# A change to a kernel

A Trainium2 kernel in raw Bass. Each change is traced through the code before it is run; then its result is given, and at the end why.

## The inputs

From the reference program:

~~~python
kernel_name = 'mk_seq_postln_d2_jaxref_r4_6f1f05'
~~~

The reference program's inputs, by name, type and shape:

~~~text
L0_attn_x: float32 [1, 2048, 512]
L0_attn_Wq: float32 [512, 512]
L0_attn_Wk: float32 [512, 512]
L0_attn_Wv: float32 [512, 512]
L0_attn_Wo: float32 [512, 512]
L0_attn_lq1: float32 [16]
L0_attn_lk1: float32 [16]
L0_attn_lq2: float32 [16]
L0_attn_lk2: float32 [16]
L0_ffn_G: float32 [512, 8]
L0_ffn_gate_w: float32 [8, 64, 512]
L0_ffn_up_w: float32 [8, 64, 512]
L0_ffn_down_w: float32 [8, 512, 64]
L0_ffn_lora_A: float32 [8, 16, 512]
L0_ffn_lora_B: float32 [8, 512, 16]
L1_attn_W_in: float32 [8512, 512]
L1_attn_conv_w: float32 [4352, 1, 4]
L1_attn_conv_b: float32 [4352]
L1_attn_dt_bias: float32 [64]
L1_attn_A_log: float32 [64]
L1_attn_D_param: float32 [64]
L1_attn_norm_w: float32 [4096]
L1_attn_W_out: float32 [512, 4096]
L1_ffn_w_gate: int8 [512, 2048]
L1_ffn_w_up: int8 [512, 2048]
L1_ffn_w_down: int8 [2048, 512]
L1_ffn_s_gate: float32 [2048]
L1_ffn_s_up: float32 [2048]
L1_ffn_s_down: float32 [512]
~~~

## The kernel

This version passes the check below. Parts that the changes do not touch are left out, as marked.

~~~python
import math
from contextlib import ExitStack
import concourse.bass as bass
from concourse import mybir
F32 = mybir.dt.float32
F32R = mybir.dt.float32r
BF16 = mybir.dt.bfloat16
ALU = mybir.AluOpType
ACT = mybir.ActivationFunctionType
AX = mybir.AxisListType
ds = bass.ds
P = 128
T = 2048
E = 512
TT = T // P
EK = E // P
CHUNK = 512
NCH = T // CHUNK
LN_EPS = 1e-5
NEG = -3.0e38
HD = 16
PAIRS = 16
VD = 2 * HD
LAMBDA_INIT = 0.8 - 0.6 * math.exp(-0.3 * 12)
def constants(nc, g):
    made = g.sem("constants_made")
    with nc.Block() as block:
        @block.gpsimd
        def _(pool):
# ... lines 30 to 42 stand in the diff
    pe.matmul(out, lh, rl, start=False, stop=False)
    return pe.matmul(out, lh, rh, start=False, stop=stop)
def qkv(nc, g, xT, Wq, Wk, Wv, QD, KD):
    with ExitStack() as ctx:
        sb = lambda name, shape, dt=F32: ctx.enter_context(nc.sbuf_tensor(name, shape, dt))
# ... lines 48 to 50 left out
        xraw = sb("xraw", [P, 2, T])
        NS = 4
        sh = sb("qk_high", [P, NS, CHUNK], F32R)
        sl = sb("qk_low", [P, NS, CHUNK], F32R)
        ps = [ctx.enter_context(nc.psum_tensor(f"qkv_ps{i}", [P, CHUNK], F32)) for i in range(8)]
# ... lines 56 to 59 left out
        prod, high, low = g.sem("qk_prod"), g.sem("qk_high"), g.sem("qk_low")
        out = [g.sem(f"qk_out{i}") for i in range(NS)]
        v_prod, v_done = g.sem("v_prod"), g.sem("v_done")
        outs = [(w, m, c) for c in range(NCH) for w in range(2) for m in range(EK)]
        with nc.Block() as block:
            @block.sync
            def _(sp):
# ... lines 67 to 74 left out
                for n, (w, m, c) in enumerate(outs):
                    sp.wait_ge(low, n + 1)
                    for part, s in enumerate((sh, sl)):
# ... lines 78 to 101 left out
            def _(dve):
                for w in range(3):
                    dve.wait_ge(w_high, w + 1)
                    dve.tensor_tensor(wl[w][:, :, :], wraw[w][:, :, :], wh[w][:, :, :].bitcast(F32),
                                      ALU.subtract).then_inc(w_low, 1)
                    if w < 2:
                        for k in range(2 * w, 2 * w + 2):
                            dve.wait_ge(x_high, k + 1)
                            dve.tensor_tensor(g.xl[:, k, :], xraw[:, k % 2, :], g.xh[:, k, :].bitcast(F32),
                                              ALU.subtract).then_inc(x_low, 1)
                for n, (w, m, c) in enumerate(outs):
                    dve.wait_ge(high, n + 1)
                    dve.scalar_tensor_tensor(out=sl[:, n % NS, :], in0=ps[n % 8][:, :], scalar=(HD ** -0.5, 1.0)[w],
                                             in1=sh[:, n % NS, :].bitcast(F32), op0=ALU.mult,
                                             op1=ALU.subtract).then_inc(low, 1)
            @block.tensor
            def _(pe):
                pe.wait_ge(w_low, 2)
                pe.wait_ge(x_low, EK)
                for n, (w, m, c) in enumerate(outs):
                    if n >= 8:
                        pe.wait_ge(low, n - 7)
                    for k in range(EK):
                        mm = product3(pe, ps[n % 8][:, :],
                                      (wh[w][:, k, m * P:(m + 1) * P], wl[w][:, k, m * P:(m + 1) * P]),
                                      (g.xh[:, k, c * CHUNK:(c + 1) * CHUNK], g.xl[:, k, c * CHUNK:(c + 1) * CHUNK]),
# ... lines 128 to 130 left out
                for i in range(TT):
                    if i < 8:
                        pe.wait_ge(low, len(outs) - 7 + i)
                    else:
                        pe.wait_ge(v_done, i - 7)
                    for k in range(EK):
                        mm = product3(pe, ps[i % 8][:, :],
                                      (g.xh[:, k, i * P:(i + 1) * P], g.xl[:, k, i * P:(i + 1) * P]),
                                      (wh[2][:, k, :], wl[2][:, k, :]), start=(k == 0), stop=(k == EK - 1))
# ... lines 140 to 299 stand in the diff
                dve.wait_ge(lam, 2)
                for n in range(2):
                    dve.tensor_reduce(le[:, n:n + 1], lp[:, n, :], AX.X, ALU.add).then_inc(lam_sum, 1)
                dve.wait_ge(lam_exp, 1)
                dve.tensor_tensor(le[:, 0:1], le[:, 3:4], le[:, 2:3], ALU.subtract).then_inc(lam, 1)
# ... lines 305 to 349 stand in the diff
    w_high, w_low = g.sem(f"sw_{what}_high"), g.sem(f"sw_{what}_low")
    with nc.Block() as block:
        @block.sync
        def _(sp):
            for n, (src, raw, hi, lo) in enumerate(items):
                if n >= 2:
                    sp.wait_ge(w_low, n - 1)
                sp.dma_start(raw, src).then_inc(w_in[n % 2], 16)
        @block.scalar
        def _(act):
            for n, (src, raw, hi, lo) in enumerate(items):
                act.wait_ge(w_in[n % 2], 16 * (n // 2 + 1))
                act.activation(hi, raw, ACT.Copy).then_inc(w_high, 1)
        @block.vector
        def _(dve):
            for n, (src, raw, hi, lo) in enumerate(items):
                dve.wait_ge(w_high, n + 1)
                dve.tensor_tensor(lo, raw, hi.bitcast(F32), ALU.subtract).then_inc(w_low, 1)
def rms_norm(nc, g, A):
    with ExitStack() as ctx:
        sb = lambda name, shape, dt=F32: ctx.enter_context(nc.sbuf_tensor(name, shape, dt))
# ... lines 371 to 374 left out
        with nc.Block() as block:
            @block.scalar
            def _(act):
                for i in range(TT):
                    if i >= 2:
                        act.wait_ge(summed, i - 1)
                    act.activation(sq[:, i % 2, :], A[:, i, :], ACT.Square).then_inc(squared, 1)
                act.wait_ge(biased, 1)
                act.activation(ms[:, :, :], ms[:, :, :], ACT.Sqrt).then_inc(rooted, 1)
# ... lines 384 to 398 left out
def turn(nc, g, X, xh, xl, mv=None):
    tag = g.tag()
    with ExitStack() as ctx:
        rstd = ctx.enter_context(nc.sbuf_tensor(f"rstd{tag}", [P, TT], F32))
        tp = [ctx.enter_context(nc.psum_tensor(f"turn{tag}_{b}", [P, EK, P], F32)) for b in range(LOADB)]
        eps, root, inv, normed = (g.sem(f"{n}{tag}") for n in ("ln_eps", "ln_root", "ln_inv", "ln_normed"))
        turned, high, low = (g.sem(f"{n}{tag}") for n in ("turned", "turn_high", "turn_low"))
        with nc.Block() as block:
            @block.scalar
            def _(act):
                if mv is not None:
                    act.wait_ge(eps, 1)
                    act.activation(rstd[:, :], rstd[:, :], ACT.Sqrt).then_inc(root, 1)
                for i in range(TT):
                    act.wait_ge(turned, i + 1)
                    act.activation(xh[:, :, i * P:(i + 1) * P], tp[i % LOADB][:, :, :], ACT.Copy).then_inc(high, 1)
# ... lines 415 to 451 left out
            def _(sp):
                for i in range(TT):
                    if i >= NB:
                        sp.wait_ge(added, i - NB + 1)
                    sp.dma_start(xin[:, i % NB, :], x_dram[i * P:(i + 1) * P, :]).then_inc(x_in[i % NB], 16)
            @block.tensor
            def _(pe):
                for i in range(TT):
                    if i >= NB:
                        pe.wait_ge(added, i - NB + 1)
                    for k in range(EK):
                        mm = product3(pe, ps[i % NB][:, :], (ah[:, k, i * P:(i + 1) * P], al[:, k, i * P:(i + 1) * P]),
                                      (wh[:, k, :], wl[:, k, :]), start=(k == 0), stop=(k == EK - 1))
                    mm.then_inc(done, 1)
# ... lines 466 to 475 left out
EX = 8
# ... lines 477 to 479 left out
def moe(nc, g, X, xh, xl, W, mv):
    AR = EX * RANK + EX
    with ExitStack() as ctx:
        sb = lambda name, shape, dt=F32: ctx.enter_context(nc.sbuf_tensor(name, shape, dt))
# ... lines 484 to 491 left out
        with ExitStack() as inner:
            ps = [inner.enter_context(nc.psum_tensor(f"moe_ar{b}", [P, AR], F32)) for b in range(4)]
            made, prod, read_l, read_r = g.sem("moe_made"), g.sem("moe_prod"), g.sem("moe_read_l"), g.sem("moe_read_r")
            step, exped = g.sem("moe_step"), g.sem("moe_exped")
            with nc.Block() as block:
                @block.gpsimd
                def _(pool):
                    pool.memset(lower[:, :, :], 1.0).then_inc(made, 1)
                    pool.wait_ge(made, 1)
                    pool.affine_select(out=lower[:, :, :], in_=lower[:, :, :], compare_op=ALU.is_gt, fill=0.0, base=0,
                                       pattern=[[1, EX], [-1, EX]], channel_multiplier=0).then_inc(made, 1)
                @block.tensor
                def _(pe):
                    for i in range(TT):
                        if i >= 4:
                            pe.wait_ge(read_r, i - 3)
                        for k in range(EK):
                            mm = product3(pe, ps[i % 4][:, :], (xh[:, k, i * P:(i + 1) * P], xl[:, k, i * P:(i + 1) * P]),
                                          (W["first"][0][:, k, :], W["first"][1][:, k, :]), start=(k == 0), stop=(k == EK - 1))
                        mm.then_inc(prod, 1)
                @block.scalar
                def _(act):
                    for i in range(TT):
                        act.wait_ge(prod, i + 1)
                        act.activation(lr[:, i, :], ps[i % 4][:, 0:EX * RANK], ACT.Copy).then_inc(read_l, 1)
                    act.wait_ge(step, 2)
                    act.activation(ex[:, :, :], ex[:, :, :], ACT.Exp).then_inc(exped, 1)
# ... lines 519 to 557 left out
        pb = lambda n, s: ctx.enter_context(nc.psum_tensor(n, s, F32))
# ... lines 559 to 561 left out
        turned, high, low, down = g.sem("moe_turned"), g.sem("moe_high"), g.sem("moe_low"), g.sem("moe_down")
# ... lines 563 to 644 left out
    return tuple(ctx.enter_context(nc.sbuf_tensor(f"{name}_{s}", shape, F32R)) for s in ("high", "low"))
NH = 64
# ... lines 647 to 649 left out
TAPS = 4
CL = P
XO, BO, DTO = DI, 2 * DI, 2 * DI + 2 * NS
GH = 4
GROUPS = NH // GH
# ... lines 655 to 660 left out
def scan_inputs(nc, g, xh, xl, W, ch, dt_bias, A_log, D):
    with ExitStack() as ctx:
        sb = lambda name, shape, dt=F32: ctx.enter_context(nc.sbuf_tensor(name, shape, dt))
# ... lines 664 to 667 left out
        bias = sb("si_bias", [P, NH])
# ... lines 669 to 677 left out
                def _(sp):
                    sp.dma_start(bias[:, :], dt_bias.partition_broadcast(P)).then_inc(vec_in, 16)
                    sp.dma_start(eA[:, :], A_log.partition_broadcast(P)).then_inc(vec_in, 16)
# ... lines 681 to 732 left out
        step, exped = g.sem("si_step"), g.sem("si_exped")
# ... lines 734 to 736 left out
            def _(act):
                act.wait_ge(step, 2)
                act.activation(u, u, ACT.Exp, scale=-1.0).then_inc(exped, 1)
# ... lines 740 to 763 left out
        upto, after, ones = sb("si_upto", [P, P]), sb("si_after", [P, P]), sb("si_ones", [P, P])
        made, summed, sexp, copied = g.sem("si_made"), g.sem("si_summed"), g.sem("si_sexp"), g.sem("si_copied")
# ... lines 766 to 779 left out
                def _(pe):
                    pe.wait_ge(made, 5)
                    for q, m in enumerate((upto, after, ones)):
                        for hf in range(HALVES):
                            pe.matmul(ps[2 * q + hf][:, :, :], m[:, :], dA[:, hf * HC:(hf + 1) * HC, :],
                                      start=True, stop=True).then_inc(summed, 1)
                @block.scalar
                def _(act):
                    for q in range(3):
                        for hf in range(HALVES):
                            act.wait_ge(summed, 2 * q + hf + 1)
                            act.activation(sm[:, :, hf, q + 1, :, :],
                                           ps[2 * q + hf][:, :, :].rearrange("p c (g h) -> p g c h", h=GH), ACT.Exp).then_inc(sexp, 1)
                @block.vector
                def _(dve):
                    for hf in range(HALVES):
                        dve.tensor_copy(sm[:, :, hf, 0, :, :],
                                        z[:, hf * HC:(hf + 1) * HC, :].rearrange("p c (g h) -> p g c h", h=GH)).then_inc(copied, 1)
                @block.sync
                def _(sp):
                    sp.wait_ge(sexp, 6)
                    sp.wait_ge(copied, 2)
                    sp.dma_start(D["small"], sm[:, :, :, :, :, :].rearrange("p g f k c h -> p (g f k c h)")).then_inc(stored, 16)
                    sp.dma_start(D["C"], CT).then_inc(stored, 16)
                    sp.wait_ge(stored, 32)
# ... lines 805 to 873 left out
def scan_half(nc, g, hf, S, D, Wg, WoT, tables, hist, ssq_dram, acc_dram):
    NBK = HT // CHUNK
    CB4 = CHUNK // CL
    first = hf * GROUPS
    with ExitStack() as ctx:
        sb = lambda name, shape, dt=F32: ctx.enter_context(nc.sbuf_tensor(f"{name}_{hf}", shape, dt))
        pb = lambda name, shape: ctx.enter_context(nc.psum_tensor(f"{name}_{hf}", shape, F32))
# ... lines 881 to 918 left out
        with nc.Block() as block:
# ... lines 920 to 1151 left out
            def _(dve):
                def conv(G, blk, j):
# ... lines 1154 to 1166 left out
                    for tap in range(TAPS):
                        src = xr[j][blk][:, tap:tap + CHUNK]
# ... lines 1169 to 1172 left out
                        else:
                            dve.wait_ge(S["conv_step"], n + 1 + tap)
                            last = tap == TAPS - 1
# ... lines 1176 to 1184 left out
                with dve.Fori(first, first + GROUPS) as G:
                    for s in range(-1, SLOTS):
# ... lines 1187 to 1223 left out
                        if s in (2, 4, 6, 8):
                            p = s // 2 - 1
                            blk, at = p // 2, (p % 2) * 2 * CL
# ... lines 1227 to 1242 left out
def scan_end(nc, g, X, x_dram, acc_dram, ssq_dram, mv):
    with ExitStack() as ctx:
        sb = lambda name, shape, dt=F32: ctx.enter_context(nc.sbuf_tensor(name, shape, dt))
# ... lines 1246 to 1251 left out
        made, summed, step, root = g.sem("se_made"), g.sem("se_summed"), g.sem("se_step"), g.sem("se_root")
# ... lines 1253 to 1255 left out
            def _(pool):
                pool.memset(ones[:, :], 1.0).then_inc(made, 1)
            @block.sync
            def _(sp):
                sp.dma_start(ssq[:, :], ssq_dram).then_inc(ss_in, 16)
                sp.dma_start(X[:, :, :], x_dram.rearrange("(i p) n -> p i n", p=P)).then_inc(x_in, 16)
                for i in range(TT):
                    if i >= 4:
                        sp.wait_ge(added, i - 3)
                    sp.dma_start(acc[:, i % 4, :], acc_dram[:, i, :]).then_inc(a_in[i % 4], 16)
            @block.tensor
            def _(pe):
                pe.wait_ge(made, 1)
                pe.wait_ge(ss_in, 16)
                for i in range(TT):
                    mm = pe.matmul(ps[:, i:i + 1], ssq[:, i * P:(i + 1) * P], ones[:, :], start=True, stop=True)
                mm.then_inc(summed, 1)
            @block.scalar
            def _(act):
                act.wait_ge(step, 1)
                act.activation(rstd[:, :], rstd[:, :], ACT.Sqrt).then_inc(root, 1)
# ... lines 1277 to 1293 left out
FT = FF // P
def ffn(nc, g, X, xT_dram, Wgate, Wup, Wdown, scales, s_down, st_all):
    with ExitStack() as ctx:
        sb = lambda name, shape, dt=F32: ctx.enter_context(nc.sbuf_tensor(name, shape, dt))
        pb = lambda name: ctx.enter_context(nc.psum_tensor(name, [P, CHUNK], F32))
# ... lines 1299 to 1312 left out
        gate, up, silu, fused, high, low = (g.sem("ff_" + n) for n in ("gate", "up", "silu", "fused", "high", "low"))
        down, scaled, added, stats, kept = (g.sem("ff_" + n) for n in ("down", "scaled", "added", "stats", "kept"))
        rows = [(W[k * P:(k + 1) * P, :], w[:, k, :]) for W, w in ((Wgate, wg), (Wup, wu)) for k in range(EK)]
# ... lines 1316 to 1318 left out
        ITER, PER = 2, 2 * FT
        with nc.Block() as block:
# ... lines 1321 to 1394 left out
            def _(dve):
# ... lines 1396 to 1399 left out
                with dve.Fori(0, ITER) as it:
                    for t in range(PER + 1):
# ... lines 1402 to 1410 left out
                        if t >= 1 and t % FT == 0:
                            b = t // FT - 1
                            dve.wait_ge(down, it * PER + t)
                            for i in range(4):
# ... lines 1415 to 1420 left out
                                dve.tensor_tensor(res[:, i % 2, :], row, tmp[:, :], ALU.add).then_inc(added, 1)
                                dve.wait_ge(added, n + 1)
                                dve.bn_stats(stt[:, i % 2, :], res[:, i % 2, :]).then_inc(stats, 1)
def norm_out(nc, g, X, st_all, out):
    with ExitStack() as ctx:
        mv = ctx.enter_context(nc.sbuf_tensor("no_mv", [P, TT, 2], F32))
        rstd = ctx.enter_context(nc.sbuf_tensor("no_rstd", [P, TT], F32))
        eps, root, inv, normed, stored = (g.sem("no_" + n) for n in ("eps", "root", "inv", "normed", "stored"))
        aggr = g.sem("no_aggr")
        with nc.Block() as block:
            @block.scalar
            def _(act):
                act.wait_ge(eps, 1)
                act.activation(rstd[:, :], rstd[:, :], ACT.Sqrt).then_inc(root, 1)
            @block.vector
            def _(dve):
# ... lines 1437 to 1439 left out
                dve.tensor_scalar(rstd[:, :], mv[:, :, 1], LN_EPS, None, ALU.add).then_inc(eps, 1)
                dve.wait_ge(root, 1)
                dve.reciprocal(rstd[:, :], rstd[:, :]).then_inc(inv, 1)
                dve.wait_ge(inv, 1)
                for i in range(TT):
                    dve.tensor_scalar(X[:, i, :], X[:, i, :], mv[:, i, 0:1], rstd[:, i:i + 1], ALU.subtract,
                                      ALU.mult).then_inc(normed, 1)
            @block.sync
            def _(sp):
                for i in range(0, TT, 2):
                    sp.wait_ge(normed, i + 2)
                    sp.dma_start(out[i * P:(i + 2) * P, :].rearrange("(i p) n -> p i n", p=P), X[:, i:i + 2, :]).then_inc(stored, 16)
                sp.wait_ge(stored, 16 * TT // 2)
class Shared:
    def __init__(self, nc, ctx):
        self.nc, self.ctx, self.turns, self.sems = nc, ctx, 0, []
# ... lines 1456 to 1461 stand in the diff
    def sem(self, name):
        self.sems.append(self.nc.alloc_semaphore(name=name))
        return self.sems[-1]
    def end_stage(self):
        self.nc.clear_and_free_semaphores(self.sems)
# ... lines 1467 to 1471 left out
def keep(nc, g, name, pairs):
    stored = g.sem("kept_" + name)
    with nc.Block() as block:
        @block.sync
        def _(sp):
            for src, dst in pairs:
                sp.dma_start(dst, src).then_inc(stored, 16)
            sp.wait_ge(stored, 16 * len(pairs))
def two_layers(nc, x, xT, Wq, Wk, Wv, Wo, lq1, lk1, lq2, lk2, first, gate, up, down, lora_b, scan_first, chan_table,
# ... lines 1481 to 1484 left out
    with ExitStack() as ctx:
        g = Shared(nc, ctx)
        QD, KD = dram("q_parts", [2, E, T]), dram("k_parts", [2, E, T])
        x2 = dram("x2", [T, E])
        D = dict(small=dram("scan_small", [P, GROUPS * HALVES * KINDS * HC * GH]), sums=dram("scan_sums", [3, NH, T], BF16),
                 B=dram("scan_B", [P, TT, NS]), C=dram("scan_C", [P, T]), CB=dram("scan_CB", [P, TT, P]),
                 state=dram("scan_state", [GROUPS, P, GC]), xT=[dram("x2_high", [P, EK, T]), dram("x2_low", [P, EK, T])])
        x3_parts = [dram("x3_high", [P, EK, T]), dram("x3_low", [P, EK, T])]
        acc_dram, ssq_dram = dram("scan_acc", [P, TT, E]), dram("scan_ssq", [P, T])
        mv = g.sbuf("row_stats", [P, TT, 2])
        hist = g.sbuf("conv_history", [P, 2 * GROUPS + 2, TAPS - 1])
        constants(nc, g)
        def split(c, name, src, rows, cols, raw):
            hi, lo = parts(nc, c, name, [P, rows, cols])
            slot = raw[:, 0:rows * cols].rearrange("p (k n) -> p k n", k=rows)
            return (by_row(src), slot, hi[:, :, :], lo[:, :, :]), (hi, lo)
        with nc.sbuf_tensor("V_then_X", [P, TT, E], F32) as X:
            g.V = X
            with nc.sbuf_tensor("xh", [P, EK, T], F32R) as g.xh, nc.sbuf_tensor("xl", [P, EK, T], F32R) as g.xl:
                qkv(nc, g, xT, Wq, Wk, Wv, QD, KD)
            with nc.sbuf_tensor("A", [P, TT, E], F32) as g.A:
                attention(nc, g, QD, KD, (lq1, lk1, lq2, lk2))
                g.end_stage()
                with ExitStack() as c:
                    ah, al = parts(nc, c, "aT", [P, EK, T])
                    raw = c.enter_context(nc.sbuf_tensor("wo_raw", [P, EK * E], F32))
# ... lines 1511 to 1515 left out
            with ExitStack() as c:
                xh, xl = parts(nc, c, "xT", [P, EK, T])
                turn(nc, g, X, xh, xl, mv)
                with ExitStack() as c2:
                    raw = [c2.enter_context(nc.sbuf_tensor(f"moe_raw{b}", [P, EK * E], F32)) for b in range(2)]
# ... lines 1521 to 1531 left out
                with ExitStack() as c2:
                    raw = c2.enter_context(nc.sbuf_tensor("scan_raw", [P, EK * 2 * NS + EK * NH], F32))
# ... lines 1534 to 1539 left out
                        def _(sp):
                            sp.dma_start(chan[:, :, :], chan_table).then_inc(chan_in, 16)
                            sp.wait_ge(chan_in, 16)
                        @block.vector
                        def _(dve):
                            dve.memset(hist[:, :, :], 0.0).then_inc(hist_zero, 1)
# ... lines 1546 to 1551 left out
        with nc.sbuf_tensor("X_1", [P, TT, E], F32) as X:
# ... lines 1553 to 1557 left out
            with nc.sbuf_tensor("out_stats", [P, TT, 6], F32) as st_all:
                ffn(nc, g, X, x3_parts, w_gate, w_up, w_down, scales, s_down, st_all)
                norm_out(nc, g, X, st_all, out)
def kernel(**inputs):
# ... lines 1562 to 1573 left out
    args = dict(
        x=x, xT=c(x.T), Wq=i["L0_attn_Wq"], Wk=i["L0_attn_Wk"], Wv=i["L0_attn_Wv"], Wo=i["L0_attn_Wo"],
        lq1=i["L0_attn_lq1"], lk1=i["L0_attn_lk1"], lq2=i["L0_attn_lq2"], lk2=i["L0_attn_lk2"],
        first=c(np.concatenate([i["L0_ffn_lora_A"].reshape(-1, E).T, i["L0_ffn_G"]], 1)),
# ... lines 1578 to 1596 left out
~~~

## The check

Each version is built for the chip and then run in the instruction-level simulator with its race detector on. The run must end, and the outputs must be finite and agree with the reference within bounds. A version can fail by a data race, a semaphore race, a deadlock, NaN or inf, wrong values, a read of memory that it has not written, or a refusal by the build. The simulator fills memory that was never written with NaN and refuses most reads of bytes that still belong to an earlier tile.

## Change 1, to the kernel above

~~~diff
--- before.py
+++ after.py
@@ -30,13 +30,16 @@
             pool.memset(g.ident[:, :], 0.0).then_inc(made, 1)
             pool.memset(g.identb[:, :], 0.0).then_inc(made, 1)
             pool.memset(g.causal[:, :], 0.0).then_inc(made, 1)
-            pool.wait_ge(made, 3)
+            pool.memset(g.causalT[:, :], 0.0).then_inc(made, 1)
+            pool.wait_ge(made, 4)
             for m in (g.ident, g.identb):
                 pool.affine_select(out=m[:, :], in_=m[:, :], compare_op=ALU.not_equal, fill=1.0, base=0,
                                    pattern=[[-1, P]], channel_multiplier=1).then_inc(made, 1)
             pool.affine_select(out=g.causal[:, :], in_=g.causal[:, :], compare_op=ALU.is_ge, fill=NEG, base=0,
                                pattern=[[-1, P]], channel_multiplier=1).then_inc(made, 1)
-            pool.wait_ge(made, 6)
+            pool.affine_select(out=g.causalT[:, :], in_=g.causalT[:, :], compare_op=ALU.is_ge, fill=NEG, base=0,
+                               pattern=[[1, P]], channel_multiplier=-1).then_inc(made, 1)
+            pool.wait_ge(made, 8)
 def product3(pe, out, lhs, rhs, start=True, stop=True):
     (lh, ll), (rh, rl) = lhs, rhs
     pe.matmul(out, ll, rh, start=start, stop=False)
@@ -140,160 +143,229 @@
                     mm.then_inc(v_prod, 1)
 def attention(nc, g, QD, KD, lams):
     ITER = PAIRS // 2
-    order = list(range(0, TT, 2)) + list(range(TT - 1, 0, -2))
-    rows = [(b, i) for b in range(2) for i in order]
-    NR = len(rows)
-    HALF = 1024
-    halves = [1 + (i >= TT // 2) for _, i in rows]
-    groups = [(i + 4) // 4 for _, i in rows]
-    u0 = [2 * sum(halves[:r]) for r in range(NR + 1)]
-    g0 = [sum(groups[:r]) for r in range(NR + 1)]
-    NU, NG = u0[NR], g0[NR]
-    twos = [2 * sum(h == 2 for h in halves[:r]) for r in range(NR + 1)]
-    NT = twos[NR]
-    LOADS = 16
+    PARTS = 3 * HD
+    FULL = PARTS + 2
+    OUT = 64 + VD + 1
+    units = [(c, j) for c in range(NCH) for j in range(4 * c + 4)]
+    chunks = [(i, s, c) for i in range(TT) for s in range(2) for c in range(i // 4 + 1)]
+    NU, NC = len(units), len(chunks)
+    ends = [units.index((c, 4 * c + 3)) for c in range(NCH)]
+    AHEAD, PER = 8, 3
+    M_AT = NU - 3
+    def width(u):
+        c, j = units[u]
+        return CHUNK - P * max(j - 4 * c, 0)
+    def chunk_range(u):
+        first = min(max(u - AHEAD, 0) * PER, NC)
+        return range(first, min(first + PER, NC) if u >= AHEAD else first)
+    assert chunk_range(M_AT - 2).stop == NC
     with ExitStack() as ctx:
         sb = lambda name, shape, dt=F32: ctx.enter_context(nc.sbuf_tensor(name, shape, dt))
         QS = [sb(f"QS{b}", [P, T], F32R) for b in range(2)]
         KS = [sb(f"KS{b}", [P, T], F32R) for b in range(2)]
-        Pr = [[sb(f"probs{s}_{b}", [P, T]) for b in range(3)] for s in range(2)]
-        awT = [sb(f"awT{b}", [P, 4, P]) for b in range(2)]
-        part = sb("part_max", [P, 2, 2])
-        nm = sb("neg_max", [P, 2, 2])
-        L = sb("sums", [P, 2, 2, 2])
-        Ls = sb("row_sums", [P, 2, 2])
-        rL = sb("inv_sums", [P, 2, 2])
-        rr = sb("ratio", [P, 2])
+        VS = [sb(f"VS{b}", [P, TT, 2, OUT]) for b in range(2)]
+        PT = [sb(f"probs{b}", [P, 2, CHUNK]) for b in range(3)]
+        OT = [sb(f"outT{b}", [P, CHUNK]) for b in range(2)]
+        part = sb("part_max", [P, TT, 2, NCH])
+        nm = sb("neg_max", [P, 2, TT])
+        mp = sb("neg_max_parts", [P, P], F32R)
+        mT = sb("neg_max_turned", [P, P], F32R)
+        rL = sb("inv_sums", [P, 4, 2])
+        r2 = sb("weight2", [P, 4])
+        o1, o2 = sb("out1", [P, 4, VD]), sb("out2", [P, 4, VD])
         lv = sb("lambda_vecs", [P, 4, HD])
         lp = sb("lambda_products", [P, 2, HD])
         le = sb("lambda_sums", [P, 4])
-        slot = [ctx.enter_context(nc.psum_tensor(f"score{i}", [P, HALF], F32)) for i in range(3)]
-        tp = ctx.enter_context(nc.psum_tensor("awT_ps", [P, 4, P], F32))
-        po = ctx.enter_context(nc.psum_tensor("pv_ps", [P, VD], F32))
-        lam_in, lam = g.sem("lam_in"), g.sem("lam")
-        lam_sum, lam_exp = g.sem("lam_sum"), g.sem("lam_exp")
-        loaded = [g.sem("qk_loaded0"), g.sem("qk_loaded1")]
-        scored, part_ready, max_ready = g.sem("scored"), g.sem("part_ready"), g.sem("max_ready")
-        exped, sums_ready, inv_ready, ratio_ready = g.sem("exped"), g.sem("sums"), g.sem("inv"), g.sem("ratio")
-        combined, turned, turned_out = g.sem("combined"), g.sem("turned"), g.sem("turned_out")
-        pv_done, pv_part, pv_read = g.sem("pv_done"), g.sem("pv_part"), g.sem("pv_read")
+        pa = [ctx.enter_context(nc.psum_tensor(f"max_scores{i}", [P, CHUNK], F32)) for i in range(2)]
+        pb = [ctx.enter_context(nc.psum_tensor(f"prob_scores{i}", [P, 2, CHUNK], F32)) for i in range(2)]
+        po = ctx.enter_context(nc.psum_tensor("times_v", [P, CHUNK], F32))
+        tp = ctx.enter_context(nc.psum_tensor("turned_out", [P, 4, P], F32))
+        setup, lam_in, lam, lam_sum, lam_exp = (g.sem("at_" + n) for n in ("setup", "lam_in", "lam", "lam_sum", "lam_exp"))
+        loaded, max_in = [[g.sem(f"{n}{b}") for b in range(2)] for n in ("at_loaded", "at_max_in")]
+        max_scored, max_part, max_all = g.sem("max_scored"), g.sem("max_part"), g.sem("max_all")
+        max_high, max_low, max_turned, max_copied = (g.sem("max_" + n) for n in ("high", "low", "turned", "copied"))
+        scored, exped, v_staged, pv = g.sem("scored"), g.sem("exped"), g.sem("v_staged"), g.sem("pv")
+        out_copied, out_turned, out_inv, out_weight = (g.sem("out_" + n) for n in ("copied", "turned", "inv", "weight"))
+        out_weighed, out_read, out_done = g.sem("out_weighed"), g.sem("out_read"), g.sem("out_done")
         def load(sp, b, pair):
             for s in range(2):
-                for r in range(4):
+                for r in range(3):
                     at = 64 * s + HD * r
-                    sp.dma_start(QS[b][at:at + HD, :].bitcast(F32), QD[r // 2, ds(pair * VD + s * HD, HD), :]).then_inc(loaded[b], 16)
-                    sp.dma_start(KS[b][at:at + HD, :].bitcast(F32), KD[r % 2, ds(pair * VD + s * HD, HD), :]).then_inc(loaded[b], 16)
+                    for dst, src, which in ((QS, QD, r // 2), (KS, KD, r % 2)):
+                        sp.dma_start(dst[b][at:at + HD, :].bitcast(F32), src[which, ds(pair * VD + s * HD, HD), :]).then_inc(loaded[b], 16)
+        def max_rows(sp, b, n):
+            sp.wait_ge(max_copied, n)
+            for k in range(2):
+                for s in range(2):
+                    at = (2 * k + s) * TT
+                    sp.dma_start(QS[b][64 * s + PARTS + k:64 * s + PARTS + k + 1, :].bitcast(F32),
+                                 mT[at:at + TT, :].bitcast(F32)).then_inc(max_in[b], 16)
         with nc.Block() as block:
+            @block.gpsimd
+            def _(pool):
+                for b in range(2):
+                    pool.memset(KS[b][:, :].bitcast(F32), 1.0).then_inc(setup, 1)
+                for b in range(2):
+                    pool.memset(VS[b][:, :, :, :], 0.0).then_inc(setup, 1)
+                pool.memset(mp[:, :].bitcast(F32), 0.0).then_inc(setup, 1)
+                pool.memset(part[:, :, :, :], NEG).then_inc(setup, 1)
+                pool.wait_ge(setup, 6)
+                for b in range(2):
+                    for s in range(2):
+                        pool.memset(VS[b][:, :, s, 64 * s + VD], 1.0).then_inc(setup, 1)
             @block.sync
             def _(sp):
                 for n, v in enumerate(lams):
                     sp.dma_start(lv[:, n, :], v.partition_broadcast(P)).then_inc(lam_in, 16)
+                sp.wait_ge(setup, 2)
+                load(sp, 0, 0)
+                max_rows(sp, 0, 1)
+                def stage(it, b, last):
+                    if last or b:
+                        sp.wait_ge(scored, it * 2 * NU + b * NU)
+                    else:
+                        sp.wait_ge(scored, it * 2 * NU)
+                    load(sp, 1 - b, 2 * it + b if last and b else 2 * it + b + 1)
+                    max_rows(sp, 1 - b, 2 * it + b + 2)
+                with sp.Fori(0, ITER - 1) as it:
+                    for b in range(2):
+                        stage(it, b, False)
                 for b in range(2):
-                    load(sp, b, b)
-                with sp.Fori(1, ITER) as it:
-                    for b in range(2):
-                        sp.wait_ge(scored, (it - 1) * NU + u0[(b + 1) * TT])
-                        load(sp, b, 2 * it + b)
+                    stage(ITER - 1, b, True)
             @block.tensor
             def _(pe):
+                def max_scores(b, base, n):
+                    i, s, c = chunks[n]
+                    w = min(CHUNK, (i + 1) * P - c * CHUNK)
+                    pe.wait_ge(max_part, base + max(n - 1, 0))
+                    rows = slice(64 * s, 64 * s + PARTS)
+                    mm = pe.matmul(pa[n % 2][:, 0:w], QS[b][rows, i * P:(i + 1) * P], KS[b][rows, c * CHUNK:c * CHUNK + w],
+                                   start=True, stop=True)
+                    if c == i // 4:
+                        mm = pe.matmul(pa[n % 2][:, w - P:w], g.identb[:, :], g.causal[:, :], start=False, stop=True,
+                                       skip_group_check=True)
+                    mm.then_inc(max_scored, 1)
+                def turn_maxima(n):
+                    pe.wait_ge(max_low, n)
+                    pe.transpose(tp[:, 0, :], mp[:, :].bitcast(F32), g.ident[:, :]).then_inc(max_turned, 1)
+                def scores(p, b, u):
+                    c, j = units[u]
+                    w = width(u)
+                    pe.wait_ge(exped, p * NU + max(u - 1, 0))
+                    for s in range(2):
+                        rows = slice(64 * s, 64 * s + FULL)
+                        mm = pe.matmul(pb[u % 2][:, s, 0:w], KS[b][rows, j * P:(j + 1) * P],
+                                       QS[b][rows, (c + 1) * CHUNK - w:(c + 1) * CHUNK], start=True, stop=True)
+                        if j >= 4 * c:
+                            mm = pe.matmul(pb[u % 2][:, s, 0:P], g.identb[:, :], g.causalT[:, :], start=False, stop=True,
+                                           skip_group_check=True)
+                    mm.then_inc(scored, 1)
+                def times_v(p, b, u, chunk=None):
+                    c, j = units[u]
+                    w = width(u)
+                    pe.wait_ge(exped, p * NU + u + 1)
+                    if u == 0:
+                        pe.wait_ge(v_staged, (p + 1) * 2)
+                    if j == 0:
+                        pe.wait_ge(out_copied, p * NCH + c)
+                    for s in range(2):
+                        mm = pe.matmul(po[0:OUT, CHUNK - w:CHUNK], VS[b][:, j, s, :], PT[u % 3][:, s, 0:w],
+                                       start=(j == 0 and s == 0), stop=(j == 4 * c + 3 and s == 1))
+                        if s == 0 and chunk is not None:
+                            max_scores(1 - b, (p + 1) * NC, chunk)
+                    mm.then_inc(pv, 1)
+                def turn_out(p, c):
+                    pe.wait_ge(out_copied, p * NCH + c + 1)
+                    pe.wait_ge(out_read, p * NCH + c)
+                    if c == 0 or c == NCH - 1:
+                        pe.wait_ge(max_copied, p + 1 + (c == NCH - 1))
+                    for k in range(4):
+                        mm = pe.transpose(tp[:, k, 0:OUT], OT[c % 2][0:OUT, k * P:(k + 1) * P], g.ident[0:OUT, 0:OUT])
+                    mm.then_inc(out_turned, 1)
+                pe.wait_ge(setup, 10)
+                pe.wait_ge(loaded[0], 16 * 12)
+                for n in range(NC):
+                    max_scores(0, 0, n)
+                turn_maxima(1)
                 with pe.Fori(0, ITER) as it:
-                    for t in range(NR + 2):
-                        todo = []
-                        if t < NR:
-                            b, i = rows[t]
-                            if i == order[0]:
-                                pe.wait_ge(loaded[b], (it + 1) * 16 * LOADS)
-                        def unit(n):
-                            u = u0[t] + n
-                            s, hf = n // halves[t], n % halves[t]
-                            cols = min(HALF, (i + 1) * P - hf * HALF)
-                            pe.wait_ge(exped, it * NU + max(u - 2, 0))
-                            diag = hf == halves[t] - 1
-                            for c in range(0, cols, CHUNK):
-                                w = min(CHUNK, cols - c)
-                                mm = pe.matmul(slot[u % 3][:, c:c + w], QS[b][64 * s:64 * s + 64, i * P:(i + 1) * P],
-                                               KS[b][64 * s:64 * s + 64, hf * HALF + c:hf * HALF + c + w],
-                                               start=True, stop=True)
-                            if diag:
-                                mm = pe.matmul(slot[u % 3][:, cols - P:cols], g.identb[:, :], g.causal[:, :],
-                                               start=False, stop=True, skip_group_check=True)
-                            mm.then_inc(scored, 1)
-                        def turn(n):
-                            r = t - 2
-                            gg = g0[r] + n
-                            if n == 0:
-                                pe.wait_ge(combined, it * NR + r + 1)
-                            pe.wait_ge(turned_out, it * NG + gg)
-                            for j in range(4 * n, min(4 * n + 4, rows[r][1] + 1)):
-                                mm = pe.transpose(tp[:, j % 4, :], Pr[0][r % 3][:, j * P:(j + 1) * P], g.ident[:, :])
-                            mm.then_inc(turned, 1)
-                        def times_v(n):
-                            r = t - 2
-                            br, ir = rows[r]
-                            gg = g0[r] + n
-                            pe.wait_ge(turned_out, it * NG + gg + 1)
-                            if n == 0:
-                                pe.wait_ge(pv_read, it * NR + r)
-                            for j in range(4 * n, min(4 * n + 4, ir + 1)):
-                                mm = pe.matmul(po[:, :], awT[gg % 2][:, j % 4, :], g.V[:, j, ds(it * 2 * VD + br * VD, VD)],
-                                               start=(j == 0), stop=(j == ir))
-                            if n == groups[r] - 1:
-                                mm.then_inc(pv_done, 1)
-                            else:
-                                mm.then_inc(pv_part, 1)
-                        nu = 2 * halves[t] if t < NR else 0
-                        ng = groups[t - 2] if t >= 2 else 0
-                        if ng:
-                            turn(0)
-                        for n in range(max(nu, ng)):
-                            if n < nu:
-                                unit(n)
-                            if n + 1 < ng:
-                                turn(n + 1)
-                            if n < ng:
-                                times_v(n)
+                    for b in range(2):
+                        p = it * 2 + b
+                        pe.wait_ge(max_in[b], (it + 1) * 64)
+                        for u in range(NU):
+                            scores(p, b, u)
+                            if u == AHEAD:
+                                pe.wait_ge(loaded[1 - b], (it + 1 + b) * 16 * 12)
+                            mine = list(chunk_range(u)) + [None] * PER
+                            if mine[0] is not None:
+                                max_scores(1 - b, (p + 1) * NC, mine[0])
+                            if u >= 1:
+                                times_v(p, b, u - 1, mine[1])
+                            if mine[2] is not None:
+                                max_scores(1 - b, (p + 1) * NC, mine[2])
+                            if u - 3 in ends:
+                                turn_out(p, ends.index(u - 3))
+                            if u == M_AT:
+                                pe.wait_ge(out_read, p * NCH + NCH - 1)
+                                turn_maxima(p + 2)
+                        times_v(p, b, NU - 1)
+                        turn_out(p, NCH - 1)
             @block.scalar
             def _(act):
                 act.wait_ge(lam_sum, 2)
                 act.activation(le[:, 2:4], le[:, 0:2], ACT.Exp).then_inc(lam_exp, 1)
                 with act.Fori(0, ITER) as it:
-                    for t in range(NR + 2):
-                        def exps(s):
-                            for hf in range(halves[t]):
-                                u = u0[t] + s * halves[t] + hf
-                                cols = min(HALF, (rows[t][1] + 1) * P - hf * HALF)
-                                if hf == 0:
-                                    act.wait_ge(max_ready, it * 2 * NR + 2 * t + s + 1)
-                                if hf == 0 and s == 0:
-                                    act.wait_ge(turned, it * NG + (g0[t - 2] if t >= 3 else 0))
-                                act.activation(Pr[s][t % 3][:, hf * HALF:hf * HALF + cols], slot[u % 3][:, 0:cols],
-                                               ACT.Exp, bias=nm[:, t % 2, s:s + 1],
-                                               accum_out=L[:, t % 2, s, hf:hf + 1]).then_inc(exped, 1)
-                        def out(n):
-                            gg = g0[t - 2] + n
-                            cnt = min(4, rows[t - 2][1] + 1 - 4 * n)
-                            act.wait_ge(turned, it * NG + gg + 1)
-                            r = max(x for x in range(NR) if g0[x] <= max(gg - 2, 0))
-                            if gg >= 2:
-                                last = gg - 2 == g0[r + 1] - 1
-                                if last:
-                                    act.wait_ge(pv_done, it * NR + r + 1)
-                                else:
-                                    act.wait_ge(pv_part, it * (NG - NR) + (gg - 2 - r) + 1)
-                            else:
-                                act.wait_ge(pv_done, it * NR)
-                            act.activation(awT[gg % 2][:, 0:cnt, :], tp[:, 0:cnt, :], ACT.Copy).then_inc(turned_out, 1)
-                        ng = groups[t - 2] if t >= 2 else 0
-                        for n in range(min(2, ng)):
-                            out(n)
-                        if t < NR:
-                            exps(0)
-                        for n in range(2, ng):
-                            out(n)
-                        if t < NR:
-                            exps(1)
+                    for b in range(2):
+                        p = it * 2 + b
+                        def copy_out(c):
+                            act.wait_ge(pv, p * NU + ends[c] + 1)
+                            act.wait_ge(out_turned, p * NCH + c - 1 if c or b else it * 2 * NCH)
+                            act.activation(OT[c % 2][0:OUT, :], po[0:OUT, :], ACT.Copy).then_inc(out_copied, 1)
+                        for u in range(NU):
+                            w = width(u)
+                            act.wait_ge(scored, p * NU + u + 1)
+                            act.wait_ge(pv, p * NU + max(u - 2, 0))
+                            act.activation(PT[u % 3][:, :, 0:w], pb[u % 2][:, :, 0:w], ACT.Exp).then_inc(exped, 1)
+                            if u - 1 in ends:
+                                copy_out(ends.index(u - 1))
+                        copy_out(NCH - 1)
             @block.vector
             def _(dve):
+                def maxima(base, ns):
+                    for n in ns:
+                        i, s, c = chunks[n]
+                        w = min(CHUNK, (i + 1) * P - c * CHUNK)
+                        dve.wait_ge(max_scored, base + n + 1)
+                        dve.tensor_reduce(part[:, i, s, c:c + 1], pa[n % 2][:, 0:w], AX.X, ALU.max).then_inc(max_part, 1)
+                def split_maxima(n):
+                    dve.wait_ge(max_part, n * NC)
+                    dve.tensor_reduce(nm[:, :, :].rearrange("p s i -> p i s"), part[:, :, :, :], AX.X, ALU.max,
+                                      negate=True).then_inc(max_all, 1)
+                    dve.wait_ge(max_all, n)
+                    flat = nm[:, :, :].rearrange("p s i -> p (s i)")
+                    dve.wait_ge(max_turned, n - 1)
+                    dve.tensor_copy(mp[:, 0:2 * TT], flat).then_inc(max_high, 1)
+                    dve.wait_ge(max_high, n)
+                    dve.tensor_tensor(mp[:, 2 * TT:4 * TT], flat, mp[:, 0:2 * TT].bitcast(F32), ALU.subtract).then_inc(max_low, 1)
+                def copy_maxima(n):
+                    dve.wait_ge(max_turned, n)
+                    if not isinstance(n, int):
+                        dve.wait_ge(*stored_before)
+                    dve.tensor_copy(mT[:, :], tp[:, 0, :]).then_inc(max_copied, 1)
+                def combine(p, c):
+                    n = p * NCH + c
+                    dve.wait_ge(out_turned, n + 1)
+                    sums = tp[:, :, :].rearrange("p k (s n) -> p k s n", s=2)[:, :, :, VD]
+                    dve.reciprocal(rL[:, :, :], sums).then_inc(out_inv, 1)
+                    dve.wait_ge(out_inv, n + 1)
+                    dve.tensor_scalar(r2[:, :], rL[:, :, 1], g.neg_lam[:, :], None, ALU.mult).then_inc(out_weight, 1)
+                    dve.tensor_tensor(o1[:, :, :], tp[:, :, 0:VD], rL[:, :, 0].unsqueeze(2).to_broadcast([P, 4, VD]),
+                                      ALU.mult).then_inc(out_weighed, 1)
+                    dve.wait_ge(out_weight, n + 1)
+                    dve.tensor_tensor(o2[:, :, :], tp[:, :, 64:64 + VD], r2[:, :].unsqueeze(2).to_broadcast([P, 4, VD]),
+                                      ALU.mult).then_inc(out_read, 1)
+                    dve.wait_ge(out_weighed, n + 1)
+                    dve.wait_ge(out_read, n + 1)
+                    dve.tensor_tensor(g.A[:, 4 * c:4 * c + 4, ds(p * VD, VD)], o1[:, :, :], o2[:, :, :], ALU.add).then_inc(out_done, 1)
                 dve.wait_ge(lam_in, 64)
                 for n in range(2):
                     dve.tensor_tensor(lp[:, n, :], lv[:, 2 * n, :], lv[:, 2 * n + 1, :], ALU.mult).then_inc(lam, 1)
@@ -305,45 +377,25 @@
                 dve.wait_ge(lam, 3)
                 dve.tensor_scalar(g.neg_lam[:, :], le[:, 0:1], -LAMBDA_INIT, None, ALU.add).then_inc(lam, 1)
                 dve.wait_ge(lam, 4)
+                dve.wait_ge(setup, 10)
+                maxima(0, range(NC))
+                split_maxima(1)
+                copy_maxima(1)
                 with dve.Fori(0, ITER) as it:
-                    for t in range(NR + 2):
-                        if t < NR:
-                            for s in range(2):
-                                for hf in range(halves[t]):
-                                    u = u0[t] + s * halves[t] + hf
-                                    cols = min(HALF, (rows[t][1] + 1) * P - hf * HALF)
-                                    dve.wait_ge(scored, it * NU + u + 1)
-                                    if halves[t] == 1:
-                                        dve.tensor_reduce(nm[:, t % 2, s:s + 1], slot[u % 3][:, 0:cols], AX.X, ALU.max,
-                                                          negate=True).then_inc(max_ready, 1)
-                                    else:
-                                        dve.tensor_reduce(part[:, s, hf:hf + 1], slot[u % 3][:, 0:cols], AX.X,
-                                                          ALU.max).then_inc(part_ready, 1)
-                                if halves[t] == 2:
-                                    dve.wait_ge(part_ready, 2 * (it * NT + twos[t] + s + 1))
-                                    dve.tensor_reduce(nm[:, t % 2, s:s + 1], part[:, s, :], AX.X, ALU.max,
-                                                      negate=True).then_inc(max_ready, 1)
-                        if 1 <= t <= NR:
-                            r = t - 1
-                            n = (rows[r][1] + 1) * P
-                            dve.wait_ge(exped, it * NU + u0[r + 1])
-                            dve.tensor_reduce(Ls[:, r % 2, :], L[:, r % 2, :, 0:halves[r]], AX.X, ALU.add).then_inc(sums_ready, 1)
-                            dve.wait_ge(sums_ready, it * NR + r + 1)
-                            dve.reciprocal(rL[:, r % 2, :], Ls[:, r % 2, :]).then_inc(inv_ready, 1)
-                            dve.wait_ge(inv_ready, it * NR + r + 1)
-                            dve.scalar_tensor_tensor(out=rr[:, r % 2:r % 2 + 1], in0=Ls[:, r % 2, 0:1],
-                                                     scalar=rL[:, r % 2, 1:2], in1=g.neg_lam[:, :], op0=ALU.mult,
-                                                     op1=ALU.mult).then_inc(ratio_ready, 1)
-                            dve.wait_ge(ratio_ready, it * NR + r + 1)
-                            dve.scalar_tensor_tensor(out=Pr[0][r % 3][:, 0:n], in0=Pr[1][r % 3][:, 0:n],
-                                                     scalar=rr[:, r % 2:r % 2 + 1], in1=Pr[0][r % 3][:, 0:n],
-                                                     op0=ALU.mult, op1=ALU.add).then_inc(combined, 1)
-                        if t >= 2:
-                            r = t - 2
-                            br, ir = rows[r]
-                            dve.wait_ge(pv_done, it * NR + r + 1)
-                            dve.tensor_scalar(g.A[:, ir, ds(it * 2 * VD + br * VD, VD)], po[:, :], rL[:, r % 2, 0:1],
-                                              None, ALU.mult).then_inc(pv_read, 1)
+                    for b in range(2):
+                        p = it * 2 + b
+                        for s in range(2):
+                            dve.tensor_copy(VS[b][:, :, s, 64 * s:64 * s + VD], g.V[:, :, ds(p * VD, VD)]).then_inc(v_staged, 1)
+                        for u in range(NU):
+                            maxima((p + 1) * NC, chunk_range(u))
+                            if u - 4 in ends:
+                                combine(p, ends.index(u - 4))
+                            if u == M_AT - 1:
+                                split_maxima(p + 2)
+                            if u == M_AT:
+                                stored_before = (max_in[b], (it + 1) * 64)
+                                copy_maxima(p + 2)
+                        combine(p, NCH - 1)
 LOADB = 4
 def split_weights(nc, g, what, items):
     w_in = [g.sem(f"sw_{what}_in{b}") for b in range(2)]
@@ -1456,6 +1508,7 @@
         self.ident = self.sbuf("ident", [P, P])
         self.identb = self.sbuf("identb", [P, P], BF16)
         self.causal = self.sbuf("causal", [P, P], BF16)
+        self.causalT = self.sbuf("causalT", [P, P], BF16)
         self.neg_lam = self.sbuf("neg_lam", [P, 1])
     def sbuf(self, name, shape, dt=F32):
         return self.ctx.enter_context(self.nc.sbuf_tensor(name, shape, dt))
~~~

### Trace

1. Hunks in order.
 - `constants` adds a memset and an affine_select of `causalT`, with waits 4 and 8 on `made`.
 - `attention` is rebuilt: QS/KS per pass parity, VS, PT, OT, `mp`, `mT`, PSUM `pa`, `pb`, `po`, `tp`, and new semaphores.
 - Pool, sync, PE, ACT and DVE streams are rewritten.
 - `Shared` allocates `causalT`.

2. Constants. Four memsets then `wait_ge(made, 4)`; two identity selects, causal and causalT make 8. causalT keeps q-k >= 0 with partition k and free q, which is right for turned scores. `-3.0e38` is finite in bf16.

3. Space. PSUM: `pa` 2 banks, `pb` 2x2, `po` 1, `tp` [P,4,128] fp32 1: eight of eight. SBUF: six 8 KiB probs and awT leave; VS 24832 bytes, PT 12 KiB and OT 4 KiB enter. It shrinks.

4. Counts. NU = 4+8+12+16 = 40, NC = 2*(4+8+12+16) = 80, ends = 3, 11, 23, 39, M_AT = 37. chunk_range(8) = 0..2, chunk_range(34) = 78..79, chunk_range(35) is empty with stop 80, so the assertion holds.

5. Are the operands initialised? KS is memset to 1.0 before `sp.wait_ge(setup, 2)`; loads fill rows 0-47 and 64-111, leaving ones at 48, 49, 112, 113. QS rows 48 and 49 are read only by `FULL` slices, after `pe.wait_ge(max_in[b], (it + 1) * 64)`. `part` is NEG where c exceeds i//4, `mp` columns 64-127 are zero, and VS has zeros plus ones at 32 and 96; DVE and PE wait for setup 10 = 6+4. All are written first.

6. Are the max rows in the right order? `mp` columns are (high/low, s, i), so `mT` row (2k+s)*16+i holds queries of tile i. The 16x128 source flows into a 1x2048 row as i*128+q, the query index. The shapes differ across the DMA; the Trainium skill does describe DMAs whose two sides split dims differently, so this is not taken as a fault.

7. Score and probability slots. Scores(u) waits `exped` >= p*40+u-1, so exp(u-2) has left pb[u%2]. Exp(u) waits `pv` >= p*40+u-2, so times_v(u-3) has left PT[u%3]. For u=0 both wait for the whole preceding pass. Trip u=5 runs scores(5), then times_v(4) with j=0, waiting out_copied >= 1; ACT makes that copy after exp(4), needing pv >= 4, which PE gave at u=4. No cycle there.

8. `po`: the start matmul at j=0 has w=512, covering the bank, and later j narrow to their causal columns. The s=0 and s=1 contributions add zeros in each other's columns. Chunk matmuls between them go to `pa`, another bank, so the written bits are untouched.

9. `tp` has two users. turn_out waits out_read p*4+c, plus max_copied p+1 at c=0 and p+2 at c=3. turn_maxima at u=37 waits out_read p*4+3, met by DVE's combine(2) at u=27. DVE's split at u=36 precedes, and copy at u=37 follows PE's transpose. This closes for both conflict and deadlock.

10. OT[c%2] reuse: c=0, b=1 waits p*4-1, meaning the preceding pass's c=2 is turned; b=0 waits for all eight per iteration. VS[b] is rewritten after combine(p-1,3), which implies that PE finished pass p-2. The sums at `tp` columns 32 and 96 lie inside OUT=97, and each combine reads at most one PSUM tensor per instruction.

11. QS/KS reload. stage at pass p waits scored p*40, so pass p-1's reads are over before buffer 1-b is refilled. PE waits loaded[1-b] at u=8: 192 for the first b=0, 384 for loaded[0] at b=1. The last stage reloads pair 15, in bounds, and PE still waits for it (loaded[0] >= 9*192).

12. Does every DMA have a waiter? `max_rows` adds 64 to max_in[b] per call. max_in[1] gets eight calls, and 8*64 = 512 is awaited at it=7, b=1. max_in[0] gets the call before the loop plus one from each of eight b=1 stages: 9*64 = 576. The waits on max_in[0] are `pe.wait_ge(max_in[b], (it + 1) * 64)` and `stored_before`, whose largest value at it=7 is 512. So 576 is awaited by nobody.

13. Follow those last four DMAs. At it=7, b=1 the sync engine waits max_copied 17, met by DVE at u=37 of the last pass. It then issues four DMAs from `mT` into rows of QS[0], and its stream ends. No other printed line waits for their landing. PE's turn_out only waits max_copied 17, which precedes the issue.

14. What comes after? `attention` leaves its ExitStack, freeing QS and mT, and the caller runs `g.end_stage()`, which calls `clear_and_free_semaphores(self.sems)`, max_in[0] among them. Sixteen-count increments still owed by four DMAs are not ordered with that clear. The Trainium skill's DMA page says the completion semaphore is the ordering an author has. Could the block's end cover it? An engine reaching the end shows only that the DMA was issued; neighbouring code such as `keep` and `norm_out` ends with an explicit wait on its stores.

15. The freed bytes are a second consequence: `aT` parts and `wo_raw` may be allocated over QS or mT while these writes are outstanding. That follows the clear in program order.

16. Weighing. The arithmetic, slots and deadlock order close. The unclosed place is the final dummy `max_rows(sp, 0, 17)`: 64 increments on max_in[0] with no wait before the clear. In time the DMAs probably land during the remaining three units, but nothing orders them, and a race detector judges order. The clear is met before any reuse of memory, so a semaphore race is the forecast, with a data race behind it. The remaining doubt is whether the block's exit itself waits for DMA completion.

Verdict before the run: it fails with a semaphore race (chance of passing: 30 in 100).

### Result

The version failed with a semaphore race.

~~~text
SemaphoreRace: Pool (I-4448) clears semaphore 126:at_max_in0 from 576 to 0 but is not ordered after these increments of it, which may then land after it:
  SP (I-1215) (incremented it to 528)
  SP (I-1216) (incremented it to 544)
  SP (I-1217) (incremented it to 560)
  SP (I-1218) (incremented it to 576)
~~~

## Trying a fix

Steps 12 to 14 found it: SP's I-1215 to I-1218 are the four DMAs of the final `max_rows`, raising `at_max_in0` from 512 to 576, while the largest wait is 512. Pool's clear I-4448 needs a wait for 576 on `sp` before its stream ends.

~~~diff
--- before.py
+++ after.py
@@ -233,4 +233,5 @@
                 for b in range(2):
                     stage(ITER - 1, b, True)
+                sp.wait_ge(max_in[0], (ITER + 1) * 64)
             @block.tensor
             def _(pe):
~~~

`(ITER + 1) * 64` is 576, exactly nine calls of four increments of 16, so the wait ends and covers all four DMAs before the clear and the reuse of `QS` and `mT`. `max_in[1]` and both `loaded` semaphores already have final waits on PE. No space is added, and no engine waits for this point inside the block. The remaining risk is a later fault or wrong values that the race hid, since the outputs had not been compared. Chance of passing: 88 in 100.

The patched version passed the check.

The run confirms that waiting for 576 on `sp` orders the last four increments before the clear, and that no further fault stood behind the race in the simulator; the patched version was not run on a chip. The patch cures the fault with one wait. It gives up only the freedom of those writes to land after the Block, and keeps the load and max rows for a pass that does not exist. Leaving out the `max_rows` call of the last stage would also bring `max_in[0]` down to 512, its largest wait; that was not run.

## Why change 1 failed

The rule, from the message, is that a clear must be ordered after every earlier increment of the semaphore, which may otherwise land after it. Before the change nothing was prefetched past the last pass: each `loaded[b]` rose by 256 an iteration to 8 × 256 = 2048, and PE waited for exactly that.

The DMA page gives only the completion semaphore as order. On a chip a late increment could leave a cleared semaphore nonzero, or a late row could land in reused QS bytes. The pass's tail may usually hide this; not run.

The trace in hindsight. The forecast was right. Step 12 decided it, and steps 13 and 14 carried it to the clear.

The result settles the doubt left in step 16: the end of the Block does not order the completion of these four SP DMAs before the clear. The patched version, which keeps the 16 × 128 to one-row DMA of step 6, settles that shape for the simulator only. The reuse of QS or mT bytes in step 15 is not reported by the message. The patched version does not have it for these DMAs, since sync waits for 576 before its stream ends. That step's allocation was offered as a possibility.

To carry over. When a pipelined loop prefetches for a pass beyond the last one, total the increments of each semaphore that DMAs raise and compare them with its largest wait. If the total is higher and the DMAs are issued by `sp`, as here, either leave out the DMAs that nobody needs or wait for the full count before the semaphore is cleared or the buffers are freed.
